# A change to a kernel

A Trainium2 kernel in raw Bass. Each change is traced through the code before it is run; then its result is given, and at the end why.

## The inputs

The reference program's inputs, by name, type and shape:

~~~text
x: float32 [3125, 128]
src: int32 [53125]
dst: int32 [53125]
edge_attr_32: float32 [53125, 32]
L0_gnn_Wq: float32 [128, 128]
L0_gnn_bq: float32 [128]
L0_gnn_Wk: float32 [128, 128]
L0_gnn_bk: float32 [128]
L0_gnn_Wv: float32 [128, 128]
L0_gnn_bv: float32 [128]
L0_gnn_We: float32 [32, 8]
L0_gnn_be: float32 [8]
L0_gnn_Wo: float32 [128, 128]
L0_gnn_bo: float32 [128]
L1_gnn_W: float32 [128, 128]
L1_gnn_b: float32 [128]
~~~

## The kernel

This version passes the check below. Parts that the changes do not touch are left out, as marked.

~~~python
from contextlib import ExitStack
import numpy as np
import concourse.bass as bass
# ... lines 4 to 9 stand in the diff
AX_X = mybir.AxisListType.X
P = 128
N = 3125
NT = 25
NPAD = NT * P
E = 53125
T = 13
GE = P * T
GROUPS = -(-E // GE)
H = 8
DH = 16
D = 128
EF = 32
C = H * (DH + 1)
# ... lines 24 to 28 left out
HI, LO = 50, 64
# ... lines 30 to 35 left out
        self.nc, self.eng, self.sem, self.base, self.k = nc, eng, sem, base, 0
    def mark(self, ins):
        self.k += 1
        ins.then_inc(self.sem, 1)
    def sync(self):
        self.eng.wait_ge(self.sem, self.base + self.k)
    def then(self, ins):
        self.mark(ins)
        self.eng.wait_ge(self.sem, self.base + self.k)
    def check(self, total):
        assert self.k == total, (self.k, total)
def wait_apart(eng, sem, value, passed):
    if not isinstance(value, int):
        value = eng.to_reg(value)
    eng.wait_ge(*passed)
    eng.wait_ge(sem, value)
# ... lines 52 to 57 stand in the diff
NN = 2
NE1 = 1
NN1 = 13
def rsqrt(link, y, v, t):
    nc_v = link.nc.vector
    link.then(nc_v.tensor_scalar(y.bitcast(I32), v.bitcast(I32), 1, None, ALU.logical_shift_right))
    link.then(nc_v.tensor_scalar(y.bitcast(I32), y.bitcast(I32), -1.0, float(0x5F3759DF), ALU.mult, ALU.add))
    for _ in range(3):
# ... lines 66 to 72 stand in the diff
    x2_tab = nc.dram_tensor("x2_tab", (NPAD, D + 1), F32, kind="Internal").ap()
    hs_tab = nc.dram_tensor("hs_tab", (NPAD, D), F32, kind="Internal").ap()
    dinv_tab = nc.dram_tensor("dinv_tab", (NPAD, 1), F32, kind="Internal").ap()
    od_tab = nc.dram_tensor("od_tab", (NPAD, 1), F32, kind="Internal").ap()
# ... lines 77 to 79 left out
    with ExitStack() as ctx:
        def sb(name, shape, dt=F32):
            return ctx.enter_context(nc.sbuf_tensor(name, shape, dt))
        def pb(name, shape, dt=F32):
            return ctx.enter_context(nc.psum_tensor(name, shape, dt))
        def sem(name):
            return ctx.enter_context(nc.semaphore(name))
        ident = sb("ident", [P, P])
        iota = sb("iota", [P, P])
        imj = sb("imj", [P, P])
# ... lines 90 to 96 left out
        be_s = sb("be_s", [1, H])
        wo_s = sb("wo_s", [P, D])
# ... lines 99 to 105 left out
        first_i = sb("first_i", [P, GROUPS], I32)
        first_f = sb("first_f", [P, GROUPS])
        base_f = sb("base_f", [P, GROUPS])
        base_i = sb("base_i", [P, GROUPS], I32)
        delta = sb("delta", [P, GROUPS])
        ofirst = sb("ofirst", [P, GROUPS])
        dloc = sb("dloc", [P, GROUPS, T])
        fwd_reset = sb("fwd_reset", [P, GROUPS, T])
        bwd_reset = sb("bwd_reset", [P, GROUPS, T])
        fwd_reset8 = sb("fwd_reset8", [P, GROUPS, H, T])
        bwd_reset8 = sb("bwd_reset8", [P, GROUPS, H, T])
# ... lines 117 to 128 left out
        xt = sb("xt", [P, NT, D + 1])
# ... lines 130 to 137 left out
        idx = sb("idx", [P, 2, T], I32)
# ... lines 139 to 141 left out
        kv = sb("kv", [P, 2, T, 2 * D])
        S = sb("S", [P, 2, T, P])
        ST = sb("ST", [P, 2, T, P])
        prod = sb("prod", [P, 2, 4, D])
# ... lines 146 to 159 left out
        shift = sb("shift", [P, 2, P])
        R = sb("R", [P, 2, C + 1])
        fb = sb("fb", [P, H])
        rden = sb("rden", [P, H])
# ... lines 164 to 172 left out
        ss_t = sb("ss_t", [P, NT])
        dinv_t = sb("dinv_t", [P, NT])
        sm = sb("sm", [P, 8, NT])
        rat = sb("rat", [P, NT])
# ... lines 177 to 188 stand in the diff
        e_query = kv[:, 0, 0, 0:D]
        e_kv = kv[:, 0, 1, :]
        e_old = kv[:, 0, 2, 0:SC]
        e_new = kv[:, 0, 3, 0:SC]
        e_prod = kv[:, 0, 4, 0:D]
        same_dst, same_src, far_dst, dst_rep, src_rep = [ST[:, 0, i, :] for i in range(5)]
        sc_rep = S[:, 0, 0:H, :]
        sc_seen = S[:, 1, 0:H, :]
        e_wv = wv[:, 0, :]
# ... lines 198 to 205 stand in the diff
        ps_s = [pb(f"ps_s{i}", [P, 512]) for i in range(2)]
        ps_b = pb("ps_b", [P, 512])
        ps_r = pb("ps_r", [P, 512])
        ps_c = pb("ps_c", [P, 512])
        ps_f = pb("ps_f", [P, 512])
        p_bias = ps_c[:, 384:384 + HT]
        p_v1 = ps_b[0:H, 128:256]
        p_c1 = ps_b[:, 256:256 + H]
        p_v2 = ps_b[0:H, 288:416]
        p_c2 = ps_b[:, 416:416 + H]
        p_rc = ps_c[:, 0:C + 1]
        p_fb = ps_c[:, 256:256 + H]
        s_in = sem("s_in")
# ... lines 219 to 238 left out
        s_tab = [sem(f"s_tab{i}") for i in range(2)]
# ... lines 240 to 287 left out
        s_b1d = sem("s_b1d")
        s_hs = sem("s_hs")
# ... lines 290 to 295 left out
        s_odl = sem("s_odl")
        s_dvst = sem("s_dvst")
        s_odw = sem("s_odw")
        s_faults = sem("s_faults")
# ... lines 300 to 305 stand in the diff
        s_agg1 = sem("s_agg1")
        s_R1 = sem("s_R1")
        s_ss1 = sem("s_ss1")
        s_zz1 = sem("s_zz1")
# ... lines 310 to 321 left out
        (s_e_blank1, s_e_init1, s_e_idx1, s_e_put1, s_e_rep1, s_e_repT1, s_e_same1, s_e_sum1, s_e_new1, s_e_own1) = (
            s_dfac, s_fac, s_facd, s_z, s_p, s_wv, s_agg, s_agg1, s_rc, s_R)
        s_e_got1 = s_g1
        (s_n_got1, s_n_z1, s_n_ss1, s_n_norm1, s_n_th1, s_n_y1, s_n_put1, s_n_own1) = (
            s_xw1[0], s_zz1, s_ss1, s_norm1, s_th1, s_y1, s_yst, s_d1)
# ... lines 327 to 332 stand in the diff
            return bank[:, i % 4 * D:(i % 4 + 1) * D]
        def known(g):
            return isinstance(g, int)
        def orderly(eng, passed):
            wait_apart(eng, s_orderly, 1, passed)
            return eng.to_reg(eng.value_load(orderly_i[0:1, 0:1], min_val=0, max_val=1))
        @block.sync
        def _(sp):
            for c in range(NT // PCH):
                rows = slice(PCH * c, PCH * c + PCH)
                sp.dma_start(xt[:, rows, 0:D], node_rows(x)[:, rows, :]).then_inc(s_xin[c], 16)
            for dst, src in ((wqkv_s[:], wqkv), (bqkv_s[:], bqkv.partition_broadcast(P)), (ident[:], ident_in)):
                sp.dma_start(dst, src).then_inc(s_w, 16)
            for dst, src in ((iota[:], iota_in), (imj[:], imj_in),
# ... lines 347 to 353 stand in the diff
            for k in range(4):
                sp.dma_start(we4[EF * k:EF * k + EF, H * k:H * k + H], we).then_inc(s_in, 16)
            for c in range(NT // PCH):
                sp.wait_ge(s_qkv, PCH * (c + 1))
                rows = slice(PCH * c, PCH * c + PCH)
                sp.dma_start(node_rows(q_tab)[:, rows, :], qkv[:, c % 2, :, 0:D]).then_inc(s_tab[c % 2], 16)
                sp.dma_start(node_rows(kv_tab)[:, rows, :], qkv[:, c % 2, :, D:3 * D]).then_inc(s_tab[c % 2], 16)
# ... lines 361 to 363 left out
            sp.dma_start(line[:], line_tab.partition_broadcast(H)).then_inc(s_line, 16)
            sp.wait_ge(s_base, 1)
            sp.wait_ge(s_tab[0], 32 * 3)
            sp.wait_ge(s_tab[1], 32 * 2)
            def base_of(g):
                return sp.value_load(base_i[0:1, g:g + 1] if known(g) else base_i[0:1, bass.ds(g, 1)],
                                     min_val=0, max_val=N - P)
            def load_edges(g, b):
                if not (known(g) and g < 2):
                    wait_apart(sp, s_bias, g - 1, (s_base, 1))
                sp.dma_start(attr_s[:, b, 0:3, :],
                             attr[bass.ds(g, 1), 0:3 * P, :].rearrange("o (k p) e -> p (o k) e", p=P)).then_inc(s_attr[b], 16)
                sp.dma_start(attr_s[0:EF, b, 3, :],
                             attr[bass.ds(g, 1), 3 * P:T * EF, :].rearrange("o p e -> p (o e)")).then_inc(s_attr[b], 16)
# ... lines 378 to 380 left out
                sp.dma_start(qwin[:, b, :], q_tab[bass.ds(w, P), :]).then_inc(s_qwin[b], 16)
            def load_nodes(g, b):
# ... lines 383 to 385 left out
                sp.dma_start(xwin[:, b, 0:D], x[bass.ds(w, P), :]).then_inc(s_xwin[b], 16)
            def store_nodes(g, b):
# ... lines 388 to 391 left out
                sp.dma_start(x2_tab[bass.ds(w, P), :], x2[:, b, :]).then_inc(s_x2st, 16)
            in_order = orderly(sp, (s_base, 1))
            with sp.If_eq(in_order, 1):
# ... lines 395 to 399 left out
                sp.dma_start(x2_tab[N:NPAD, :], zero_rows[:]).then_inc(s_pad, 16)
# ... lines 401 to 463 left out
            with sp.Else():
# ... lines 465 to 468 left out
                def node_tile(n, rows=P):
                    sp.dma_start(e_old[:, 0:D], sum_tab[bass.ds(n * P, P), :]).then_inc(s_n_got1, 16)
                    sp.dma_start(xwin[:, 0, 0:D], x2_tab[bass.ds(n * P, P), 0:D]).then_inc(s_n_got1, 16)
                    sp.dma_start(xwin[:, 0, D:D + 1], dinv_tab[bass.ds(n * P, P), :]).then_inc(s_n_got1, 16)
                    wait_apart(sp, s_n_y1, n + 1, (s_base, 1))
                    sp.dma_start(out[bass.ds(n * P, rows), :], y_out[0:rows, 0, :]).then_inc(s_n_put1, 16)
# ... lines 475 to 479 left out
        def _(pool):
            nc.gpsimd.memset(we4[:], 0.0).then_inc(s_pool0, 1)
            pool.wait_ge(s_tab[0], 32 * 3)
            pool.wait_ge(s_tab[1], 32 * 2)
            def at(j):
                return bass.IndirectOffsetOnAxis(ap=e_idx[:, j:j + 1], axis=0)
            def gather(g, b):
                wait_apart(pool, s_idx, g + 1, (s_tab[0], 32 * 3))
                if not (known(g) and g < 2):
                    wait_apart(pool, s_wv, g - 1, (s_tab[0], 32 * 3))
                for c, (t0, t1) in enumerate(CH):
                    for t in range(t0, t1):
                        pool.indirect_dma_start(out=kv[:, b, t, :], out_offset=None, in_=kv_tab,
                                                in_offset=bass.IndirectOffsetOnAxis(ap=idx[:, b, t:t + 1], axis=0))\
# ... lines 494 to 501 left out
            with pool.Else():
                pool.wait_ge(s_e_init, 16 * (NT + 1))
                with pool.Fori(0, TILES) as k:
                    wait_apart(pool, s_e_idx, 2 * k + 2, (s_tab[0], 32 * 3))
                    for i, (rows, tab, j) in enumerate(((e_query, q_tab, 0), (e_kv, kv_tab, 1), (e_old, state_tab, 0),
                                                        (e_od[:, 0:1], od_tab, 1))):
                        pool.indirect_dma_start(out=rows, out_offset=None, in_=tab, in_offset=at(j)).then_inc(s_e_got[i], 16)
                    wait_apart(pool, s_e_new, k + 1, (s_tab[0], 32 * 3))
                    pool.indirect_dma_start(out=state_tab, out_offset=at(0), in_=e_new, in_offset=None).then_inc(s_e_put[0], 16)
# ... lines 511 to 530 stand in the diff
                    wait_apart(pool, s_e_idx1, 2 * k + 2, (s_tab[0], 32 * 3))
                    pool.indirect_dma_start(out=e_kv[:, 0:D], out_offset=None, in_=hs_tab, in_offset=at(1)).then_inc(s_e_got1[0], 16)
                    pool.indirect_dma_start(out=e_old[:, 0:D], out_offset=None, in_=sum_tab, in_offset=at(0))\
                        .then_inc(s_e_got1[1], 16)
                    wait_apart(pool, s_e_new1, k + 1, (s_tab[0], 32 * 3))
                    pool.indirect_dma_start(out=sum_tab, out_offset=at(0), in_=e_new[:, 0:D], in_offset=None)\
                        .then_inc(s_e_put1, 16)
        @block.vector
        def _(dve):
# ... lines 540 to 547 left out
            def set_idx(g, b, ready):
                V.tensor_copy(idx[:, b, :], src_i[:, g, :] if known(g) else
                              src_i[:, bass.ds(g, 1), :].rearrange("p g t -> p (g t)")).then_inc(ready, 1)
# ... lines 551 to 568 left out
            def norm_tile(i):
                if i >= 4:
                    dve.wait_ge(s_xnT, i - 3)
                V.tensor_scalar(xn[:, i % 4, :], xt[:, i, 0:D], mv[:, i, 0:1], rs_a[:, i:i + 1],
                                ALU.subtract, ALU.mult).then_inc(s_xn, 1)
            def qkv_tile(i):
                c = i // PCH
                dve.wait_ge(s_qkvp, i + 1)
                if i % PCH == 0 and c >= 2:
                    dve.wait_ge(s_tab[c % 2], 32 * (c // 2))
                V.tensor_tensor(qkv[:, c % 2, i % PCH, :], ps_q[i % 2][:, 0:3 * D], bqkv_s[:],
# ... lines 580 to 586 stand in the diff
                norm_tile(i + 3)
                qkv_tile(i)
            GT3 = [P, GROUPS, T]
            pre.then(V.tensor_copy(first_f[:], first_i[:]))
            pre.then(V.tensor_scalar(base_f[:], first_f[:], float(N - P), None, ALU.min))
            V.tensor_copy(base_i[:], base_f[:]).then_inc(s_base, 1)
            pre.mark(V.memset(delta[:, 0:1], 0.0))
            pre.mark(V.tensor_tensor(delta[:, 1:], base_f[:, 1:], base_f[:, :-1], ALU.subtract))
# ... lines 595 to 600 stand in the diff
            pre.mark(V.tensor_tensor(checks[:, c1_:c2_], dst_i[:, :, 0], before_i[:], ALU.is_lt))
            pre.mark(V.scalar_tensor_tensor(out=checks[:, c2_:c3].rearrange("p (g t) -> p g t", g=GROUPS), in0=dloc[:],
# ... lines 603 to 609 stand in the diff
                    norm_tile(i + 3)
                qkv_tile(i)
                if i == 8:
                    dve.wait_ge(s_faultsT, 1)
                    pre.then(V.tensor_reduce(faults_row[:, 0:1], ps_b[0:1, 0:P], AX_X, ALU.add))
                    V.tensor_scalar(orderly_i[:], faults_row[:, 0:1], 0.5, None, ALU.is_lt).then_inc(s_orderly, 1)
            pre.mark(V.tensor_tensor(ofirst[:], first_f[:], base_f[:], ALU.subtract))
# ... lines 617 to 624 left out
            V.tensor_scalar(nloc[:], dloc[:], -1.0, None, ALU.mult).then_inc(s_nloc, 1)
# ... lines 626 to 630 left out
            def col(tile, g):
                return tile[:, g:g + 1] if known(g) else tile[:, bass.ds(g, 1)]
            def col3(tile, g):
                return (tile[:, g:g + 1, :] if known(g) else tile[:, bass.ds(g, 1), :]).rearrange("p g t -> p (g t)")
            def one_hots(g, b, used, ready, t0=0):
                if not (known(g) and g < 2):
                    dve.wait_ge(used, g - 1)
                V.tensor_scalar(shift[:, b, :], imj[:], col(delta, g), None, ALU.is_equal).then_inc(ready, 1)
                V.tensor_tensor(S[:, b, t0:T, :], col3(dloc, g)[:, t0:T].unsqueeze(2).to_broadcast([P, T - t0, P]),
                                iota[:].unsqueeze(1).to_broadcast([P, T - t0, P]), ALU.is_equal).then_inc(ready, 1)
            one_hots(0, 0, None, s_S, TA)
            dve.wait_ge(s_partT, 1)
            V.tensor_copy(part_rows[0:GROUPS, :], ps_b[0:GROUPS, 0:P]).then_inc(s_partrow, 1)
            V.tensor_copy(part_rows[GROUPS:, :], ps_b[GROUPS:2 * GROUPS, 0:P][:, ::-1]).then_inc(s_partrow, 1)
# ... lines 645 to 652 left out
            def source_one_hots(g, b):
                if not (known(g) and g < 2):
                    dve.wait_ge(s_hist, g - 1)
                for oh, part, m in ((oh_hi, hi_f, HI), (oh_lo, lo_f, LO)):
                    V.tensor_tensor(oh[:, b], col3(part, g).unsqueeze(1).to_broadcast([P, m, T]),
                                    rep_hi[:, 0:m, :], ALU.is_equal).then_inc(s_oh, 1)
            def add_counts(g):
# ... lines 660 to 662 left out
                V.tensor_tensor(od_s[:], od_s[:], ps_f[0:HI, 3 * D:3 * D + LO], ALU.add).then_inc(s_od, 1)
# ... lines 664 to 759 left out
            def step(g, b, edges=True, nodes=True, more=True, far=True):
                A = Steps(nc, dve, s_dA, NA * g)
# ... lines 762 to 830 left out
            def node_tile(n):
# ... lines 832 to 836 left out
                V.tensor_tensor(agn[:].rearrange("p (h d) -> p h d", h=H), old3[:, :, 0:DH],
                                rden[:].unsqueeze(2).to_broadcast([P, H, DH]), ALU.mult).then_inc(s_n_agn, 1)
                dve.wait_ge(s_n_o, n + 1)
                V.tensor_tensor(x2[:, 0, 0:D], ps_f[:, D:2 * D], e_kv[:, 0:D], ALU.add).then_inc(s_n_x2, 1)
                V.tensor_copy(x2[:, 0, D:D + 1], e_old[:, H + C:SC]).then_inc(s_n_x2, 1)
                st.check(NN)
            def edge_tile1(k):
# ... lines 844 to 846 left out
                V.tensor_scalar(same_dst, ps_s[0][:, 0:P], e_ids[:, 0:1], None, ALU.is_equal).then_inc(s_e_same1, 1)
# ... lines 848 to 850 left out
                V.tensor_tensor(e_new[:, 0:D], e_old[:, 0:D], ps_r[:, 0:D], ALU.add).then_inc(s_e_new1, 1)
                dve.wait_ge(s_e_put1, 16 * k + 16)
            def node_tile1(n):
# ... lines 854 to 863 left out
                V.scalar_tensor_tensor(out=y_out[:, 0, :], in0=agn[:], scalar=a_, in1=xwin[:, 0, 0:D],
                                       op0=ALU.mult, op1=ALU.add).then_inc(s_n_y1, 1)
                st.check(NN1)
            in_order = orderly(dve, (s_tab[0], 32))
            with dve.If_eq(in_order, 1):
# ... lines 869 to 874 left out
                step(GROUPS - 1, 1, more=False, far=False)
                step(GROUPS, 0, edges=False)
            with dve.Else():
# ... lines 878 to 881 left out
                V.memset(od_t[:], 0.0).then_inc(s_e_blank, 1)
                dve.wait_ge(s_e_init, 16 * (NT + 1))
                with dve.Fori(0, TILES) as k:
# ... lines 885 to 895 stand in the diff
            M_.then(V.tensor_tensor(v2[:, 1, :], xt[:, :, D], od_t[:], ALU.add))
            M_.then(V.tensor_scalar(v2[:, 1, :], v2[:, 1, :], 1.0, None, ALU.max))
            rsqrt(M_, y2[:], v2[:], t2[:])
            V.tensor_copy(dinv_t[:], y2[:, 1, :]).then_inc(s_dinv, 1)
            for i in range(NT):
                if i >= 4:
                    dve.wait_ge(s_xn2T, i - 3)
                V.tensor_scalar(xn[:, i % 4, :], xt[:, i, 0:D], mv[:, i, 0:1], y2[:, 0, i:i + 1],
                                ALU.subtract, ALU.mult).then_inc(s_xn2, 1)
# ... lines 905 to 923 left out
            M_.then(V.scalar_tensor_tensor(out=t_, in0=lnv[:], scalar=-0.5, in1=ser, op0=ALU.mult, op1=ALU.add))
            M_.then(V.scalar_tensor_tensor(out=t_, in0=nc_, scalar=SERIES_BELOW, in1=t_, op0=ALU.is_lt, op1=ALU.mult))
            M_.then(V.scalar_tensor_tensor(out=at_, in0=lnv[:], scalar=0.5, in1=t_, op0=ALU.mult, op1=ALU.add))
            M_.then(V.tensor_tensor(a_, at_, y_, ALU.mult))
            M_.then(V.tensor_tensor(a_, a_, y2[:, 1, :], ALU.mult))
            dve.wait_ge(s_h1, NT)
            for i in range(NT):
                dve.wait_ge(s_b1d, i + 1)
                V.scalar_tensor_tensor(out=hs_t[:, i, :], in0=h1_of(i), scalar=a_[:, i:i + 1], in1=b1d[:, i % 2, :],
# ... lines 933 to 949 stand in the diff
                V.tensor_tensor(nrm[:], ss[:], y_, ALU.mult).then_inc(s_norm1, 1)
                dve.wait_ge(s_th1, g + 1)
                st.then(V.tensor_scalar(a_, y_, 1e15, th[:], ALU.min, ALU.mult))
                if not (known(g) and g < 2):
                    dve.wait_ge(s_yst, 16 * (g - 1))
# ... lines 955 to 970 stand in the diff
                    edge_tile1(k)
                with dve.Fori(0, NT) as n:
                    node_tile1(n)
        @block.scalar
        def _(act):
            A = nc.scalar
            for i in range(NT):
                act.wait_ge(s_xnT, i + 1)
# ... lines 979 to 985 stand in the diff
                if 0 in chunks and not (known(g) and g < 2):
                    act.wait_ge(s_agg, g - 1)
                for c in chunks:
                    t0, t1 = CH[c]
                    for t in range(t0, t1):
                        A.activation(S[:, b, t, :], iota[:], ACT.Abs, bias=nloc[:, g, t:t + 1] if known(g) else
                                     nloc[:, bass.ds(g, 1), t:t + 1].rearrange("p g t -> p (g t)")).then_inc(s_Sab, 1)
                    act.wait_ge(s_Sab, TA * g + t1)
                    A.activation(S[:, b, t0:t1, :], S[:, b, t0:t1, :], ACT.Relu, bias=1.0, scale=-1.0).then_inc(s_Sa, 1)
            def turn_copies(g, b, chunks):
                if 0 in chunks and not (known(g) and g < 2):
                    act.wait_ge(s_qt, NCH * (g - 1))
                for c in chunks:
# ... lines 999 to 1001 left out
                    A.copy(ST[:, b, t0:t1, :].rearrange("p t e -> p (t e)"), ps_s[c % 2][:, 0:w]).then_inc(s_st, 1)
            def agg_copy(g):
# ... lines 1004 to 1006 left out
                A.copy(agT[:], ps_f[:, 0:D]).then_inc(s_agT, 1)
            def edge_part(g, b):
                act.wait_ge(s_dfac, g + 1)
                A.activation(fac[:], dfac[:], ACT.Exp).then_inc(s_fac, 1)
# ... lines 1011 to 1030 left out
            for h in range(H):
                A.copy(fwd_reset8[:, :, h, :], fwd_reset[:]).then_inc(s_reset8, 1)
                A.copy(bwd_reset8[:, :, h, :], bwd_reset[:, :, ::-1]).then_inc(s_reset8, 1)
# ... lines 1034 to 1042 left out
            with act.Else():
                with act.Fori(0, TILES) as k:
                    wait_apart(act, s_e_z, 2 * k + 2, (s_reset, 2))
                    A.activation(e_exp[:], e_exp[:], ACT.Exp).then_inc(s_e_exp, 1)
                with act.Fori(0, NT) as n:
                    wait_apart(act, s_n_agTp, n + 1, (s_reset, 2))
                    A.copy(agT[:], ps_f[:, 0:D]).then_inc(s_n_agT, 1)
            for i in range(NT):
# ... lines 1051 to 1053 left out
                A.activation(hT[:, i % 2, :], turned[i % 2][:, 0:D], ACT.Relu).then_inc(s_h2T, 1)
            act.wait_ge(s_dinv, 1)
            for i in range(2):
                A.activation(b1d[:, i, :], b1_s[:], ACT.Copy, scale=dinv_t[:, i:i + 1]).then_inc(s_b1d, 1)
            act.wait_ge(s_nc, 1)
            A.activation(lnv[:], rat[:], ACT.Ln, bias=1.0).then_inc(s_ln, 1)
            for i in range(2, NT):
                act.wait_ge(s_hs, i - 1)
                A.activation(b1d[:, i % 2, :], b1_s[:], ACT.Copy, scale=dinv_t[:, i:i + 1]).then_inc(s_b1d, 1)
            def norm_part(g):
                act.wait_ge(s_zz1, g + 1)
# ... lines 1065 to 1076 stand in the diff
                    A.activation(hsq[:, 0, :], agn[:], ACT.Square, accum_out=ss[:]).then_inc(s_n_ss1, 1)
                    wait_apart(act, s_n_norm1, n + 1, (s_reset, 2))
                    A.activation(th[:], nrm[:], ACT.Tanh).then_inc(s_n_th1, 1)
        @block.tensor
        def _(pe):
            M = nc.tensor
            pe.wait_ge(s_w, 16 * 3)
            def turn_tile(i):
# ... lines 1085 to 1087 left out
                M.transpose(ps_s[i % 2][:, 0:D], xn[:, i % 4, :], ident[:]).then_inc(s_xnT, 1)
            turn_tile(0)
            for i in range(NT):
                if i + 1 < NT:
                    turn_tile(i + 1)
                pe.wait_ge(s_hT, i + 1)
                if i >= 2:
# ... lines 1095 to 1101 stand in the diff
            M.transpose(ps_b[0:2 * GROUPS, 0:P], part_reset[:].rearrange("p k g -> p (k g)"), ident[:]).then_inc(s_partT, 1)
            def turn(g, b, chunks):
                for c in chunks:
# ... lines 1105 to 1109 left out
                    if not (known(g) and g == 0 and c < 2):
                        pe.wait_ge(s_st, NCH * g + c - 1)
                    for t in range(t0, t1):
                        mm = M.transpose(ps_s[c % 2][:, (t - t0) * P:(t - t0 + 1) * P], S[:, b, t, :], ident[:])
                    mm.then_inc(s_stp, 1)
            def bias(g, b, parts):
                if 0 in parts:
# ... lines 1117 to 1119 left out
                    pe.wait_ge(s_attr[b], 32 * ((g - b) // 2 + 1) if known(g) else (g + (2 - b)) * 16)
                for k in parts:
                    r, w = (P, 4 * H) if k < 3 else (EF, H)
                    mm = M.matmul(p_bias[:, 4 * H * k:4 * H * k + w], attr_s[0:r, b, k, :], we4[0:r, 0:w],
                                  start=False, stop=k == 3)
                if 3 in parts:
                    mm.then_inc(s_bias, 1)
            def query(g, b, chunks):
                if 0 in chunks:
                    pe.wait_ge(s_qwin[b], 16 * ((g - b) // 2 + 1) if known(g) else (g + (2 - b)) * 8)
                for c in chunks:
# ... lines 1131 to 1134 left out
                    for t in range(t0, t1):
                        mm = M.matmul(ps_q[c % 2][:, (t - t0) * D:(t - t0 + 1) * D], ST[:, b, t, :], qwin[:, b, :],
                                      start=True, stop=True)
                    mm.then_inc(s_qt, 1)
            def window_sums(g, b, bias_read=True):
                pe.wait_ge(s_wv, g + 1)
                for t in range(T):
                    mm = M.matmul(ps_r[:, 0:C + 1], S[:, b, t, :], wv[:, t, :], start=(t == 0), stop=(t == T - 1))
                mm.then_inc(s_agg, 1)
# ... lines 1144 to 1149 left out
                M.matmul(p_fb, isf[:], facd[:], start=True, stop=True).then_inc(s_rc, 1)
            def step(g, b, edges=True, nodes=True, more=True):
# ... lines 1152 to 1155 left out
                if edges:
# ... lines 1157 to 1159 left out
                    for t in range(T):
                        mm = M.matmul(ps_f[0:HI, 3 * D:3 * D + LO], oh_hi[:, b, :, t], oh_lo[:, b, :, t],
# ... lines 1162 to 1180 left out
                if nodes:
# ... lines 1182 to 1185 left out
                    M.matmul(ps_f[:, D:2 * D], agT[:], wo_s[:], start=False, stop=True).then_inc(s_o, 1)
# ... lines 1187 to 1204 left out
            with pe.Else():
                past = (s_part, 1)
                with pe.Fori(0, TILES) as k:
                    wait_apart(pe, s_e_rep, 2 * k + 2, past)
                    M.transpose(ps_s[0][:, 0:P], dst_rep, ident[:])
                    M.transpose(ps_s[0][:, P:2 * P], src_rep, ident[:]).then_inc(s_e_repT, 1)
                    wait_apart(pe, s_e_attr, 16 * k + 16, past)
                    M.matmul(ps_b[:, 0:H], ones_row[:], be_s[:], start=True, stop=False)
                    M.matmul(ps_b[:, 0:H], e_attr, we4[0:EF, 0:H], start=False, stop=True).then_inc(s_e_bias, 1)
                    wait_apart(pe, s_e_sc, k + 1, past)
                    for h in range(H):
                        mm = M.transpose(ps_q[h // 4][:, h % 4 * P:(h % 4 + 1) * P], sc_rep[:, h, :], ident[:])
                    mm.then_inc(s_e_scT, 1)
                    wait_apart(pe, s_e_wv, 2 * k + 2, past)
                    M.matmul(ps_r[:, 0:C + 1], same_dst, e_wv, start=True, stop=True)
                    M.matmul(ps_r[:, C + 1:C + 2], same_src, e_wv[:, C:C + 1], start=True, stop=True).then_inc(s_e_sum, 1)
                with pe.Fori(0, NT) as n:
                    wait_apart(pe, s_n_agn, n + 1, past)
                    M.transpose(ps_f[:, 0:D], agn[:], ident[:]).then_inc(s_n_agTp, 1)
                    wait_apart(pe, s_n_agT, n + 1, past)
                    M.matmul(ps_f[:, D:2 * D], ones_row[:], bo_s[:], start=True, stop=False)
                    M.matmul(ps_f[:, D:2 * D], agT[:], wo_s[:], start=False, stop=True).then_inc(s_n_o, 1)
            def turn_node(i):
# ... lines 1228 to 1230 left out
                M.transpose(turned[i % 2][:, 0:D], xn[:, i % 4, :], ident[:]).then_inc(s_xn2T, 1)
            turn_node(0)
            for i in range(NT):
                if i + 1 < NT:
# ... lines 1235 to 1254 stand in the diff
                    M.transpose(ps_s[0][:, 0:P], dst_rep, ident[:]).then_inc(s_e_repT1, 1)
                    wait_apart(pe, s_e_same1, k + 1, past)
                    wait_apart(pe, s_e_got1[0], 16 * k + 16, past)
                    M.matmul(ps_r[:, 0:D], same_dst, e_kv[:, 0:D], start=True, stop=True).then_inc(s_e_sum1, 1)
def kernel(**inputs):
    import concourse.bacc as _bacc
    from concourse.bass_utils import run_bass_kernel_spmd as _run
    a = {k: np.ascontiguousarray(v) for k, v in inputs.items()}
    def filled(v, rows, value=0):
        full = np.full((rows,) + v.shape[1:], value, v.dtype)
        full[:len(v)] = v
# ... lines 1266 to 1271 stand in the diff
    before = np.concatenate([np.full(1, -1, np.int32), runs[:-1, T - 1]]).reshape(GROUPS, P).T
    after = np.concatenate([runs[1:, 0], np.full(1, -1, np.int32)]).reshape(GROUPS, P).T
    attr = filled(a["edge_attr_32"], GROUPS * GE).reshape(GROUPS, P, T * EF).transpose(0, 2, 1)
    rows, cols = np.indices((P, P)).astype(np.float32)
    ins = {
        "x": filled(a["x"], NPAD),
        "src_t": lanes(src).reshape(P, GROUPS * T),
# ... lines 1279 to 1284 stand in the diff
        "we": a["L0_gnn_We"], "be": a["L0_gnn_be"][None, :],
        "wo": a["L0_gnn_Wo"], "bo": a["L0_gnn_bo"][None, :],
        "w1t": a["L1_gnn_W"].T, "b1": a["L1_gnn_b"][None, :],
        "ident_in": np.eye(P, dtype=np.float32), "iota_in": cols, "imj_in": rows - cols,
# ... lines 1289 to 1293 left out
    out = nc.dram_tensor("out", (N, D), F32, kind="ExternalOutput").ap()
    build(nc, out=out, **aps)
    r = _run(nc, [{f"in_{k}": v for k, v in ins.items()}], core_ids=[0])
    return r.results[0]["out"]
~~~

## The check

Each version is built for the chip and then run in the instruction-level simulator with its race detector on. The run must end, and the outputs must be finite and agree with the reference within bounds. A version can fail by a data race, a semaphore race, a deadlock, NaN or inf, wrong values, a read of memory that it has not written, or a refusal by the build. The simulator fills memory that was never written with NaN and refuses most reads of bytes that still belong to an earlier tile.

## Change 1, to the kernel above

~~~diff
--- before.py
+++ after.py
@@ -4,6 +4,7 @@
 from concourse import mybir
 F32 = mybir.dt.float32
 BF16 = mybir.dt.bfloat16
+F16 = mybir.dt.float16
 I32 = mybir.dt.int32
 ALU = mybir.AluOpType
 ACT = mybir.ActivationFunctionType
@@ -52,6 +53,10 @@
 NA = 11
 NB = 5
 N1 = 13
+DG = GROUPS // 2
+W = 16
+BANKS = [(0, 4), (4, 8), (8, 12), (12, 16), (16, 20), (20, 24), (24, NT)]
+ROUND = 12582912.0
 SC = H + C + 1
 TILES = GROUPS * T
 NE = 14
@@ -66,7 +71,7 @@
         link.then(nc_v.tensor_tensor(t, y, y, ALU.mult))
         link.then(nc_v.scalar_tensor_tensor(out=t, in0=t, scalar=-0.5, in1=v, op0=ALU.mult, op1=ALU.mult))
         link.then(nc_v.scalar_tensor_tensor(out=y, in0=t, scalar=1.5, in1=y, op0=ALU.add, op1=ALU.mult))
-def build(nc, x, src_t, dst_t, dst_before, dst_after, dst_first, attr, wqkv, bqkv, we, be, wo, bo, w1t, b1,
+def build(nc, x, src_t, dst_t, dst_before, dst_after, dst_first, dst_run, src_run, run_first, attr, wqkv, bqkv, we, be, wo, bo, w1t, b1,
           ident_in, iota_in, imj_in, out):
     q_tab = nc.dram_tensor("q_tab", (NPAD, D), F32, kind="Internal").ap()
     kv_tab = nc.dram_tensor("kv_tab", (NPAD, 2 * D), F32, kind="Internal").ap()
@@ -177,12 +182,31 @@
         lnv = sb("lnv", [P, NT])
         b1d = sb("b1d", [P, 2, D])
         hs_t = qkv[:].rearrange("p a c d -> p (a c d)")[:, 0:NT * D].rearrange("p (n d) -> p n d", d=D)
-        y_out = sb("y_out", [P, 2, D])
+        y_out = b1d
         ss = sb("ss", [P, 1])
         sm1 = sb("sm1", [P, 4])
         th = sb("th", [P, 1])
         nrm = sb("nrm", [P, 1])
-        checks = prod[:].rearrange("p a t d -> p (a t d)")[:, 0:2 * GROUPS * T + GROUPS + 2]
+        src_run_i = sb("src_run_i", [P, DG, T], I32)
+        run_row = sb("run_row", [P, DG, T])
+        run_base_i = sb("run_base_i", [P, DG, T], I32)
+        def place(tile, at, n=DG * T):
+            return tile[:, at * DG * T:at * DG * T + n]
+        def runs(words):
+            return words.rearrange("p (g t) -> p g t", g=DG)
+        early = S[:, 1].rearrange("p t e -> p (t e)")
+        run_first_i = runs(place(early, 0)).bitcast(I32)
+        dst_run_i = runs(place(early, 1)).bitcast(I32)
+        run_base = runs(place(early, 2))
+        late = bwd_reset8[:].rearrange("p g h t -> p (g h t)")
+        src_hi = runs(place(late, 0))
+        src_key = runs(place(late, 1))
+        iota_key = place(late, 2, NT * W // 2).bitcast(F16)
+        zeros_b = place(late, 3, 256)[0:1, :].bitcast(BF16)
+        oh_key = ST[:].rearrange("p a t e -> p (a t e)").bitcast(BF16)[:, 0:T * NT * W].rearrange("p (t k) -> p t k", t=T)
+        oh_node = fwd_reset8[:].rearrange("p g h t -> p (g h t)").bitcast(BF16)[:, 0:T * P].rearrange("p (t k) -> p t k", t=T)
+        counts = xt[:, :, 0:D]
+        checks = S[:, 0].rearrange("p t e -> p (t e)")[:, 0:2 * GROUPS * T + GROUPS + 2 + DG * T]
         faults = sb("faults", [P, 1])
         faults_row = sb("faults_row", [1, P])
         orderly_i = sb("orderly_i", [1, 1], I32)
@@ -198,8 +222,7 @@
         e_attr = attr_s[0:EF, 0, 3, :]
         e_idx = sb("e_idx", [P, 2], I32)
         e_ids = sb("e_ids", [P, 2])
-        e_sc = sb("e_sc", [P, H])
-        e_max = sb("e_max", [P, H])
+        e_sc, e_max = fb, rden
         e_exp = sb("e_exp", [P, 2, H])
         e_od = sb("e_od", [P, 2])
         ps_q = [pb(f"ps_q{i}", [P, 512]) for i in range(2)]
@@ -300,6 +323,10 @@
         s_faultsT = sem("s_faultsT")
         s_orderly = sem("s_orderly")
         s_idx1 = sem("s_idx1")
+        s_shift1 = sem("s_shift1")
+        s_ohr = sem("s_ohr")
+        s_cnt = sem("s_cnt")
+        s_cntc = sem("s_cntc")
         s_xw1 = [sem(f"s_xw1{i}") for i in range(2)]
         s_g1 = [sem(f"s_g1{i}") for i in range(2)]
         s_S1 = sem("s_S1")
@@ -327,6 +354,7 @@
         block = ctx.enter_context(nc.Block())
         def node_rows(tab):
             return tab.rearrange("(p n) d -> p n d", n=NT)
+        count_banks = [ps_q[0], ps_q[1], ps_s[0], ps_s[1], ps_b, ps_c, ps_f]
         turned = [ps_f, ps_c]
         def h1_of(i):
             bank = [ps_q[0], ps_q[1], ps_s[0], ps_s[1], ps_b, ps_r, turned[1]][i // 4]
@@ -347,7 +375,11 @@
                              (dst_i[:].rearrange("p g t -> p (g t)"), dst_t),
                              (src_i[:].rearrange("p g t -> p (g t)"), src_t),
                              (before_i[:], dst_before), (after_i[:], dst_after),
-                             (first_i[:], dst_first.partition_broadcast(P)), (be_s[:], be), (wo_s[:], wo),
+                             (first_i[:], dst_first.partition_broadcast(P)),
+                             (dst_run_i, dst_run.rearrange("p (g t) -> p g t", g=DG)),
+                             (src_run_i[:].rearrange("p g t -> p (g t)"), src_run),
+                             (place(early, 0).bitcast(I32), run_first.partition_broadcast(P)),
+                             (be_s[:], be), (wo_s[:], wo),
                              (bo_s[:], bo), (w1_s[:], w1t), (b1_s[:], b1.partition_broadcast(P))):
                 sp.dma_start(dst, src).then_inc(s_in, 16)
             sp.wait_ge(s_pool0, 1)
@@ -511,20 +543,20 @@
                     pool.indirect_dma_start(out=od_tab, out_offset=at(1), in_=e_od[:, 1:2], in_offset=None)\
                         .then_inc(s_e_put[1], 16)
             pool.wait_ge(s_hsst, 16 * (NT // PCH))
-            def gather1(g, b):
-                wait_apart(pool, s_idx1, g + 1, (s_tab[0], 32 * 3))
-                if not (known(g) and g < 2):
-                    wait_apart(pool, s_agg1, g - 1, (s_tab[0], 32 * 3))
+            def gather1(n, j):
+                wait_apart(pool, s_idx1, n + 1, (s_tab[0], 32 * 3))
+                if not (known(n) and n < 2):
+                    wait_apart(pool, s_agg1, 2 * n - 2, (s_tab[0], 32 * 3))
                 for t in range(T):
-                    pool.indirect_dma_start(out=kv[:, b, t, 0:D], out_offset=None, in_=hs_tab,
-                                            in_offset=bass.IndirectOffsetOnAxis(ap=idx[:, b, t:t + 1], axis=0))\
-                        .then_inc(s_g1[b], 16)
+                    pool.indirect_dma_start(out=kv[:, j, t, 0:D], out_offset=None, in_=hs_tab,
+                                            in_offset=bass.IndirectOffsetOnAxis(ap=idx[:, j, t:t + 1], axis=0))\
+                        .then_inc(s_g1[j], 16)
             with pool.If_eq(in_order, 1):
                 gather1(0, 0)
                 gather1(1, 1)
-                with pool.Fori(1, GROUPS // 2) as n:
-                    gather1(2 * n, 0)
-                    gather1(2 * n + 1, 1)
+                with pool.Fori(1, DG // 2) as m:
+                    gather1(2 * m, 0)
+                    gather1(2 * m + 1, 1)
             with pool.Else():
                 pool.wait_ge(s_e_init1, 16 * NT)
                 with pool.Fori(0, TILES) as k:
@@ -580,7 +612,7 @@
                                 ALU.add).then_inc(s_qkv, 1)
             for i in range(3):
                 norm_tile(i)
-            dve.wait_ge(s_in, 16 * 16)
+            dve.wait_ge(s_in, 16 * 19)
             set_idx(0, 0, s_idx)
             set_idx(1, 1, s_idx)
             for i in range(3):
@@ -595,6 +627,13 @@
             pre.mark(V.tensor_tensor(dloc[:], dst_i[:], base_f[:].unsqueeze(2).to_broadcast(GT3), ALU.subtract))
             pre.sync()
             pre.then(V.tensor_scalar(fwd_mask[:], dst_i[:], float(N), None, ALU.is_lt))
+            pre.mark(V.tensor_tensor(run_base, run_first_i, base_f[:, ::2].unsqueeze(2).to_broadcast([P, DG, T]),
+                                     ALU.subtract))
+            pre.then(V.tensor_tensor(run_row[:], dst_run_i, base_f[:, ::2].unsqueeze(2).to_broadcast([P, DG, T]),
+                                     ALU.subtract))
+            pre.then(V.tensor_scalar(run_base, run_base, float(P - W), None, ALU.min))
+            pre.mark(V.tensor_copy(run_base_i[:], run_base))
+            pre.then(V.tensor_tensor(run_row[:], run_row[:], run_base, ALU.subtract))
             c0, c1_, c2_, c3 = 0, GROUPS * (T - 1), GROUPS * T, 2 * GROUPS * T
             pre.mark(V.tensor_tensor(checks[:, c0:c1_].rearrange("p (g t) -> p g t", g=GROUPS),
                                      dst_i[:, :, 1:], dst_i[:, :, :-1], ALU.is_lt))
@@ -603,7 +642,10 @@
                                             scalar=float(P - 1), in1=fwd_mask[:], op0=ALU.is_gt, op1=ALU.mult))
             pre.mark(V.tensor_scalar(checks[:, c3:c3 + GROUPS], delta[:], float(P), None, ALU.is_gt))
             pre.mark(V.tensor_scalar(checks[:, c3 + GROUPS:c3 + GROUPS + 1], base_f[:, 0:1], 0.0, None, ALU.is_gt))
-            pre.then(V.tensor_scalar(checks[:, c3 + GROUPS + 1:], base_f[:, GROUPS - 1:], float(N - P), None, ALU.is_lt))
+            c4 = c3 + GROUPS + 2
+            pre.mark(V.tensor_scalar(checks[:, c4:].rearrange("p (g t) -> p g t", g=DG), run_row[:], float(W - 1), None,
+                                     ALU.is_gt))
+            pre.then(V.tensor_scalar(checks[:, c3 + GROUPS + 1:c4], base_f[:, GROUPS - 1:], float(N - P), None, ALU.is_lt))
             V.tensor_reduce(faults[:], checks, AX_X, ALU.add).then_inc(s_faults, 1)
             for i in range(3, NT):
                 if i + 3 < NT:
@@ -885,11 +927,20 @@
                     edge_tile(k)
                 with dve.Fori(0, NT) as n:
                     node_tile(n)
-            set_idx(0, 0, s_idx1)
-            set_idx(1, 1, s_idx1)
-            one_hots(0, 0, None, s_S1)
-            one_hots(1, 1, None, s_S1)
             M_ = Steps(nc, dve, s_dM, 0)
+            set_idx(1, 0, s_idx1)
+            set_idx(3, 1, s_idx1)
+            M_.then(V.tensor_scalar(src_hi, src_run_i[:], -(NT // 2), 1.0 / NT, ALU.add, ALU.mult))
+            M_.then(V.tensor_scalar(src_hi, src_hi, ROUND, None, ALU.add))
+            M_.then(V.tensor_scalar(src_hi, src_hi, ROUND, None, ALU.subtract))
+            M_.then(V.scalar_tensor_tensor(out=src_key, in0=src_hi, scalar=-float(NT), in1=src_run_i[:],
+                                           op0=ALU.mult, op1=ALU.add))
+            M_.then(V.scalar_tensor_tensor(out=src_key, in0=src_key, scalar=float(W), in1=run_row[:],
+                                           op0=ALU.mult, op1=ALU.add))
+            for k in range(0, NT * W, P):
+                w = min(P, NT * W - k)
+                M_.mark(V.tensor_scalar(iota_key[:, k:k + w], iota[:, 0:w], float(k), None, ALU.add))
+            M_.then(V.memset(zeros_b, 0.0))
             stats(M_, s_x2l)
             dve.wait_ge(s_odl, 16)
             M_.mark(V.tensor_scalar(v2[:, 0, :], mv[:, :, 1], EPS_LN, None, ALU.add))
@@ -933,17 +984,35 @@
                                        op0=ALU.mult, op1=ALU.add).then_inc(s_hs, 1)
             V.memset(R[:, 1, :], 0.0).then_inc(s_R1, 1)
             v_, y_, t_, a_ = [sm1[:, i:i + 1] for i in range(4)]
-            def out_rows(g, b, more=True):
+            def shift1(g, b):
+                if not (known(g) and g < 2):
+                    dve.wait_ge(s_agg1, g - 1)
+                V.tensor_scalar(shift[:, b, :], imj[:], col(delta, g), None, ALU.is_equal).then_inc(s_shift1, 1)
+            def one_hots1(n, j):
+                V.tensor_tensor(S[:, j], col3(dloc, 2 * n + 1).unsqueeze(2).to_broadcast([P, T, P]),
+                                iota[:].unsqueeze(1).to_broadcast([P, T, P]), ALU.is_equal).then_inc(s_S1, 1)
+            def run_one_hots(n):
+                if not (known(n) and n == 0):
+                    dve.wait_ge(s_cnt, n)
+                for t in range(T):
+                    V.tensor_scalar(oh_key[:, t, :], iota_key, run_col(src_key, n, t), None, ALU.is_equal).then_inc(s_ohr, 1)
+                    V.tensor_scalar(oh_node[:, t, :], iota[:], run_col(src_hi, n, t), None, ALU.is_equal).then_inc(s_ohr, 1)
+            def run_col(tile, n, t):
+                flat_ = tile.rearrange("p g t -> p (g t)")
+                return flat_[:, n * T + t:n * T + t + 1] if known(n) else flat_[:, bass.ds(n * T + t, 1)]
+            def out_rows(g, b, n=None, j=None, more=True, far=True):
                 st = Steps(nc, dve, s_d1, N1 * g)
                 dve.wait_ge(s_agg1, g + 1)
-                V.tensor_copy(R[:, b, 0:D], [ps_r, ps_c][b][:, 0:D]).then_inc(s_R1, 1)
+                V.tensor_copy(R[:, b, 0:D], ps_r[:, 0:D]).then_inc(s_R1, 1)
                 dve.wait_ge(s_R1, g + 2)
-                dve.wait_ge(s_xw1[b], 32 * ((g - b) // 2 + 1) if known(g) else (g + (2 - b)) * 16)
+                dve.wait_ge(s_xw1[b], 16 * (g + 2 - b))
                 V.tensor_scalar(agn[:], R[:, b, 0:D], xwin[:, b, D:D + 1], None, ALU.mult).then_inc(s_zz1, 1)
                 if more:
-                    one_hots(g + 2, b, s_agg1, s_S1)
-                    dve.wait_ge(s_g1[b], 16 * T * ((g - b) // 2 + 1) if known(g) else (g + (2 - b)) * (8 * T))
-                    set_idx(g + 2, b, s_idx1)
+                    shift1(g + 2, b)
+                if n is not None and far:
+                    one_hots1(n + 2, j)
+                    dve.wait_ge(s_g1[j], 8 * T * (n + 2 - j))
+                    set_idx(2 * n + 5, j, s_idx1)
                 dve.wait_ge(s_ss1, g + 1)
                 st.then(V.tensor_scalar(v_, ss[:], 1e-30, None, ALU.max))
                 rsqrt(st, y_, v_, t_)
@@ -955,16 +1024,25 @@
                 V.scalar_tensor_tensor(out=y_out[:, b, :], in0=agn[:], scalar=a_, in1=xwin[:, b, 0:D],
                                        op0=ALU.mult, op1=ALU.add).then_inc(s_y1, 1)
                 st.check(N1)
+            def pair(n, j, more=True, far=True):
+                if more:
+                    run_one_hots(n + 1)
+                out_rows(2 * n, 0, more=more)
+                out_rows(2 * n + 1, 1, n, j, more=more, far=far)
             with dve.If_eq(in_order, 1):
-                out_rows(0, 0)
-                out_rows(1, 1)
-                with dve.Fori(1, GROUPS // 2 - 1) as n:
-                    out_rows(2 * n, 0)
-                    out_rows(2 * n + 1, 1)
-                out_rows(GROUPS - 2, 0, more=False)
-                out_rows(GROUPS - 1, 1, more=False)
+                run_one_hots(0)
+                shift1(0, 0)
+                shift1(1, 1)
+                one_hots1(0, 0)
+                one_hots1(1, 1)
+                pair(0, 0)
+                pair(1, 1)
+                with dve.Fori(1, DG // 2 - 1) as m:
+                    pair(2 * m, 0)
+                    pair(2 * m + 1, 1)
+                pair(DG - 2, 0, far=False)
+                pair(DG - 1, 1, more=False, far=False)
             with dve.Else():
-                dve.wait_ge(s_S1, 4)
                 V.memset(e_new, 0.0).then_inc(s_e_blank1, 1)
                 dve.wait_ge(s_e_init1, 16 * NT)
                 with dve.Fori(0, TILES) as k:
@@ -979,7 +1057,7 @@
                 if i >= 2:
                     act.wait_ge(s_qkvp, i - 1)
                 A.activation(hT[:, i % 2, :], ps_s[i % 2][:, 0:D], ACT.Relu).then_inc(s_hT, 1)
-            act.wait_ge(s_in, 16 * 16)
+            act.wait_ge(s_in, 16 * 19)
             for t in range(T):
                 A.copy(be_r[:, t, :], be_s[:]).then_inc(s_ber, 1)
             def one_hots(g, b, chunks):
@@ -1065,12 +1143,20 @@
                 A.activation(hsq[:, 0, :], agn[:], ACT.Square, accum_out=ss[:]).then_inc(s_ss1, 1)
                 act.wait_ge(s_norm1, g + 1)
                 A.activation(th[:], nrm[:], ACT.Tanh).then_inc(s_th1, 1)
+            def count_copies(n):
+                act.wait_ge(s_cnt, n + 1)
+                if not (known(n) and n == 0):
+                    act.wait_ge(s_agg1, 2 * n - 1)
+                for (h0, h1), bank in zip(BANKS, count_banks):
+                    A.copy(counts[:, h0:h1, :], bank[:, 0:(h1 - h0) * P].rearrange("p (h e) -> p h e", e=P)).then_inc(s_cntc, 1)
             with act.If_eq(in_order, 1):
-                norm_part(0)
-                norm_part(1)
-                with act.Fori(1, GROUPS // 2) as n:
+                count_copies(0)
+                with act.Fori(0, DG - 1) as n:
                     norm_part(2 * n)
+                    count_copies(n + 1)
                     norm_part(2 * n + 1)
+                norm_part(GROUPS - 2)
+                norm_part(GROUPS - 1)
             with act.Else():
                 with act.Fori(0, NT) as n:
                     wait_apart(act, s_n_z1, n + 1, (s_reset, 2))
@@ -1095,7 +1181,7 @@
                     pe.wait_ge(s_qkv, i - 1)
                 M.matmul(ps_q[i % 2][:, 0:3 * D], hT[:, i % 2, :], wqkv_s[:], start=True, stop=True).then_inc(s_qkvp, 1)
                 if i == 6:
-                    pe.wait_ge(s_in, 16 * 16)
+                    pe.wait_ge(s_in, 16 * 19)
                     pe.wait_ge(s_faults, 1)
                     M.transpose(ps_b[0:1, 0:P], faults[:], ident[:]).then_inc(s_faultsT, 1)
             pe.wait_ge(s_part, 1)
@@ -1235,20 +1321,53 @@
                     turn_node(i + 1)
                 pe.wait_ge(s_h2T, i + 1)
                 M.matmul(h1_of(i), hT[:, i % 2, :], w1_s[:], start=True, stop=True).then_inc(s_h1, 1)
-            def sums(g, b):
-                pe.wait_ge(s_S1, 2 * g + 2)
-                pe.wait_ge(s_g1[b], 16 * T * ((g - b) // 2 + 1) if known(g) else (g + (2 - b)) * (8 * T))
-                bank = [ps_r, ps_c][b]
+            def count(n):
+                if not (known(n) and n == 0):
+                    pe.wait_ge(s_cntc, len(BANKS) * n)
+                for (h0, h1), bank in zip(BANKS, count_banks):
+                    M.matmul(bank[:, 0:(h1 - h0) * P], zeros_b[:, 0:P], zeros_b[:, 0:(h1 - h0) * P], start=True, stop=False)
                 for t in range(T):
-                    M.matmul(bank[:, 0:D], S[:, b, t, :], kv[:, b, t, 0:D], start=(t == 0), stop=False)
-                pe.wait_ge(s_R1, g + 1)
-                M.matmul(bank[:, 0:D], shift[:, b, :], R[:, 1 - b, 0:D], start=False, stop=True).then_inc(s_agg1, 1)
+                    if t % 4 == 0:
+                        pe.wait_ge(s_ohr, 2 * T * n + 2 * min(t + 4, T))
+                    c = n * T + t
+                    row = pe.value_load(run_base_i[:].rearrange("p g t -> p (g t)")[0:1, c:c + 1] if known(n) else
+                                        run_base_i[:].rearrange("p g t -> p (g t)")[0:1, bass.ds(c, 1)],
+                                        min_val=0, max_val=P - W)
+                    for (h0, h1), bank in zip(BANKS, count_banks):
+                        mm = M.matmul(bank[:, 0:(h1 - h0) * P].rearrange("p (h e) -> p h e", e=P)[:, :, bass.ds(row, W)],
+                                      oh_node[:, t, :], oh_key[:, t, h0 * W:h1 * W], start=False, stop=t == T - 1)
+                mm.then_inc(s_cnt, 1)
+            def carried(g, b):
+                pe.wait_ge(s_shift1, g + 1)
+                M.matmul(ps_r[:, 0:D], shift[:, b, :], R[:, 1 - b, 0:D], start=False, stop=True).then_inc(s_agg1, 1)
+            def counted_sums(n):
+                pe.wait_ge(s_cntc, len(BANKS) * (n + 1))
+                pe.wait_ge(s_R1, 2 * n + 1)
+                for i in range(NT):
+                    M.matmul(ps_r[:, 0:D], counts[:, i, :], hs_t[:, i, :], start=(i == 0), stop=False)
+                carried(2 * n, 0)
+            def gathered_sums(n, j):
+                pe.wait_ge(s_S1, n + 1)
+                pe.wait_ge(s_g1[j], 8 * T * (n + 2 - j))
+                pe.wait_ge(s_R1, 2 * n + 2)
+                for t in range(T):
+                    M.matmul(ps_r[:, 0:D], S[:, j, t, :], kv[:, j, t, 0:D], start=(t == 0), stop=False)
+                carried(2 * n + 1, 1)
+            def pair(n, j, more=True):
+                counted_sums(n)
+                if more:
+                    count(n + 1)
+                gathered_sums(n, j)
             with pe.If_eq(in_order, 1):
-                sums(0, 0)
-                sums(1, 1)
-                with pe.Fori(1, GROUPS // 2) as n:
-                    sums(2 * n, 0)
-                    sums(2 * n + 1, 1)
+                count(0)
+                pe.wait_ge(s_hs, NT)
+                pair(0, 0)
+                pair(1, 1)
+                with pe.Fori(1, DG // 2 - 1) as m:
+                    pair(2 * m, 0)
+                    pair(2 * m + 1, 1)
+                pair(DG - 2, 0)
+                pair(DG - 1, 1, more=False)
             with pe.Else():
                 with pe.Fori(0, TILES) as k:
                     wait_apart(pe, s_e_rep1, 2 * k + 2, past)
@@ -1266,6 +1385,8 @@
         return full
     def lanes(v):
         return v.reshape(GROUPS, P, T).transpose(1, 0, 2)
+    def in_runs(v):
+        return v.reshape(DG, 2, T, P)[:, 0]
     src = filled(a["src"], GROUPS * GE, N)
     dst = filled(a["dst"], GROUPS * GE, N)
     runs = dst.reshape(GROUPS * P, T)
@@ -1279,6 +1400,9 @@
         "dst_t": lanes(dst).reshape(P, GROUPS * T),
         "dst_before": before, "dst_after": after,
         "dst_first": dst[::GE][None, :],
+        "dst_run": in_runs(dst).transpose(2, 0, 1).reshape(P, DG * T),
+        "src_run": in_runs(src).transpose(2, 0, 1).reshape(P, DG * T),
+        "run_first": in_runs(dst)[:, :, 0].reshape(1, DG * T),
         "attr": attr,
         "wqkv": np.concatenate([a["L0_gnn_Wq"], a["L0_gnn_Wk"], a["L0_gnn_Wv"]], axis=1),
         "bqkv": np.concatenate([a["L0_gnn_bq"], a["L0_gnn_bk"], a["L0_gnn_bv"]])[None, :],
~~~

### Trace

1. Hunks in order.
 - F16, DG=16, W=16, BANKS (seven column ranges), ROUND. GROUPS = ceil(53125/1664) = 32.
 - `build` gains `dst_run, src_run, run_first`.
 - SBUF: `y_out = b1d`; new `src_run_i`, `run_row`, `run_base_i`; views of `S`, `bwd_reset8`, `ST`, `fwd_reset8`, `xt`; `checks` moves from `prod` to `S[:, 0]`.
 - `e_sc, e_max = fb, rden`.
 - Semaphores `s_shift1`, `s_ohr`, `s_cnt`, `s_cntc`; `count_banks` lists ps_q[0..1], ps_s[0..1], ps_b, ps_c, ps_f.
 - Three more DMAs on `s_in`; its waits become 16*19.
 - Pool: `gather1(n, j)` for odd groups only.
 - DVE: run bases, a further check, keys, iota, zeros, then `shift1`, `one_hots1`, `run_one_hots`, `out_rows`, `pair`.
 - ACT: `count_copies`. PE: `count`, `counted_sums`, `gathered_sums`, `pair`.
 - Host: `in_runs` arrays.

2. `s_in`: the list had iota, imj, dst, src, before, after, first, be, wo, bo, w1, b1, which is 12, plus four `we4` DMAs = 16. Three more give 19, matching all three printed waits.

3. View sizes. `early` is 1664 words and uses 3*208 = 624. `checks` needs 832+34+208 = 1074 of 1664. `late` is 3328 words; the last view ends at 624+256 = 880, and `iota_key` takes words 416 to 616. `oh_key` needs 13*400 = 5200 of 6656 bf16 words; `oh_node` needs 1664 of 6656. The views of one tile do not overlap. Net SBUF growth is 3*832 - 1024 - 64 = 1408 bytes; the total cannot be formed.

4. Can `checks` in `S[:, 0]` meet the first one-hots? The reduce raises `s_faults`, PE transposes after it, and DVE waits `s_faultsT` at i == 8, before `nloc` is written. DVE's one-hots come later in that stream and ACT's one-hots read `nloc`. `early` in `S[:, 1]` is last read in the `pre.then` that forms `run_row`. These close.

5. Arithmetic. `src_hi` rounds (src-12)/25 with ROUND, which gives floor(src/25); the remainder picks the column of `counts`, and `hs_t[:, i, :]` holds node p*25+i at partition p, consistent with `node_rows`. The key is lo*16+row, at most 399, exact in F16. The 123 padding edges all lie in group 31, odd, so `in_runs` never takes them and the new check does not fire on them. A run wider than 16 nodes only sends the input to the Else branch.

6. Gathers. Pool fills kv slot j for n with `s_agg1 >= 2n-2`. Slot j was last read for group 2(n-2)+1 = 2n-3, whose increment makes 2n-2. `s_g1[j]` wait 104*(n+2-j): n=0 gives 208 = 16*13, n=1 with j=1 gives 208, n=2 gives 416. `set_idx(2n+5, j)` prepares n+2. The Fori gives n = 2..13; n=13 prepares 15, the last. Pool's Fori ends at n=15. All agree.

7. `ps_r`, `R`, `shift`. `counted_sums(n)` waits `s_R1 >= 2n+1`: the memset plus 2n copies, so group 2n-1 was copied out of `ps_r`. `gathered_sums` waits 2n+2. `shift1(g+2)` waits `s_agg1 >= g+1`, so `carried(g)` has finished with that slot. For g=30 the value is 29+... corrected: `shift1(30)` waits 29, which `carried(28)` supplies. The one remaining bank is guarded.

8. Count banks between trips. `count(n)` waits `s_cntc >= 7n`, all copies of n-1; `count_copies(n)` waits `s_cnt >= n+1` and `s_agg1 >= 2n-1`, so `counts` was consumed by group 2n-2. `run_one_hots(n)` waits `s_cnt >= n`, so the old one-hots were read. The later trips hold; n == 0 is the case in which both waits of PE and DVE are skipped.

9. What do the banks hold at `count(0)`? `h1_of(i)` places the 25 layer-1 products in ps_q[0], ps_q[1], ps_s[0], ps_s[1], ps_b, ps_r and ps_c. The PE loop ends with `M.matmul(h1_of(i), hT[:, i % 2, :], w1_s[:], start=True, stop=True).then_inc(s_h1, 1)`. DVE reads them afterwards: `dve.wait_ge(s_h1, NT)`, then 25 times `V.scalar_tensor_tensor(out=hs_t[:, i, :], in0=h1_of(i), ...).then_inc(s_hs, 1)`.

10. Does PE wait for those reads before overwriting? The branch opens with `count(0)` and only then has `pe.wait_ge(s_hs, NT)`. Within `count(0)` the `s_cntc` wait is skipped, and the first instructions are `M.matmul(bank[:, 0:(h1 - h0) * P], zeros_b[:, 0:P], ..., start=True, stop=False)` over all seven banks. The first wait, on `s_ohr`, stands after them at t == 0. So once the 25th h1 matmul is issued, PE writes zeros to ps_q[0] and five more banks with h1 in them.

11. Could another chain close it? DVE's first hs read needs `s_h1 >= 25`, and that comes from the very matmul that PE issues just ahead of the zeros; PE's last earlier wait is `s_h2T >= 25`, which concerns ACT's copy of `hT`. Neither is downstream of a `s_hs` increment. In the old code `sums` began with waits on `s_S1` and `s_g1`; the gather read `hs_tab`, itself stored after `s_hs`, and it wrote only ps_r and ps_c. That indirect guard is gone for these banks. The page on PSUM in the Trainium skill says that a TensorE write and a VectorE read of one bank and quadrant at once are a collision, which the hardware neither arbitrates nor stalls. Here nothing orders the pair, so the race detector has a direct case; h1 would also be zeroed before use.

12. Remaining places. `zeros_b` is written on DVE before `xn`, which PE transposes after, so it is initialised. `y_out` in `b1d`: its first write follows `s_agg1`, which follows PE's `s_hs` wait, so all b1d reads are done. `ST` and `fwd_reset8` are overwritten after layer 0 ended. bf16 one-hots are both operands of the count matmul, and the 64-column output fits one bank.

13. Ranking: the unordered overwrite of the h1 banks is met on every in-order run, at the first instructions of `count(0)`, before any output is compared. Wrong values would be the consequence of the same fault, after the race. No printed line suggests an earlier refusal by the build. The forecast is a data race on PSUM between PE's zeroing matmuls and DVE's hs reads.

Verdict before the run: it fails with a data race (chance of passing: 4 in 100).

### Result

The version failed with a data race.

~~~text
PsumBankConflict: PSUM bank conflict (core 0): DVE READ(ps_q0) and the earlier PE WRITE(ps_q0) both use PSUM bank 0, partitions 0-31, and nothing orders them: the earlier instruction is PE instruction #2215 and engine DVE is only synchronized with PE instructions through #2214.
Prior Instruction I-5608 :  PE Matmult out=[dt.float32@ps_q0_set:[[512, 128], [1, 512]]] in=[dt.bfloat16@bwd_reset8_set+1248:[[6656, 1], [1, 512]], dt.bfloat16@bwd_reset8_set+1248:[[6656, 1], [1, 128]]] start_tensor_calc=True stop_tensor_calc=False tile_size=(32, 128) tile_position=(0, 0) 
Current Instruction I-2581 : DVE TensorScalarPtr wait:S[s_b1d]>=1 out=[dt.float32@qkv_set:[[3840, 128], [1, 128]]] in=[dt.float32@ps_q0_set:[[512, 128], [1, 128]], dt.float32@sm_set+175:[[200, 128], [1, 1]], dt.float32@b1d_set:[[256, 128], [1, 128]]] op0=AluOpType.mult reverse0=False op1=AluOpType.add reverse1=False apply_transpose=False is_tensor_scalar_addr=False is_scalar_tensor_tensor=True is_tensor_tensor_scan=False negate_second_output=False  update:S[s_hs]++1
~~~

## Trying a fix

Step 10 of the trace found it. PE instruction #2215 is the first zeroing matmul of `count(0)`, on `ps_q0`. DVE, synchronized only through #2214, still reads h1 there in I-2581, which raises `s_hs`. PE has to wait for all those reads before the first zeroing matmul.

~~~diff
--- before.py
+++ after.py
@@ -1360,6 +1360,6 @@
                 gathered_sums(n, j)
             with pe.If_eq(in_order, 1):
+                pe.wait_ge(s_hs, NT)
                 count(0)
-                pe.wait_ge(s_hs, NT)
                 pair(0, 0)
                 pair(1, 1)
~~~

The wait for 25 increments of `s_hs` now stands ahead of every write to the seven count banks, so all h1 reads are over. It adds no cycle: DVE makes the `hs_t` rows before `run_one_hots(0)` and needs nothing from `count(0)` for them. The counts of the later trips agree. The risk left is a second fault behind the first, in the column offsets read at run time or in left-out lines. Chance of passing: 84 in 100.

The patched version passed the check.

The run confirms that the wait closes the race on the h1 banks and that no second fault shows in the check; the patched version was not run on a chip. The patch cures the fault and keeps the whole change. It gives up only the overlap of the first seven zeroing matmuls with the hs reads, since the matmuls after them already wait on `s_ohr`, which DVE raises after those reads.

## Why change 1 failed

The rule that decides is the checker's, stated in the message: two engines' accesses to one bank and the same partitions need an order. The code adds that the zeros destroy live data.

A chip is at risk too (not run): hs rows could be built from zeros, or the accesses could collide.

Before the change, `sums` was protected by its `s_g1` waits, which followed the gathers from `hs_tab`.

The trace in hindsight. The forecast of a data race was right. Step 10 decided it, and it holds: `count(0)` stands before the `s_hs` wait and its first writes precede every wait inside it. Steps 9 and 11 supplied the reads and the missing chain.

Three steps leaned on lines not printed. Step 4 takes it that ACT waits for `nloc` before its one-hots. Step 11 takes it that the store to `hs_tab` waits on `s_hs`. Step 12 takes it that `turn_node` waits for `xn`, and that layer 0 has ended before `ST` and `fwd_reset8` are rewritten.

The passing run of the patched version shows, for the simulator and the input it ran, no fault in the reuse of `ST`, `fwd_reset8` and `b1d`, in the counts or in the semaphore values. The trace named no second fault, and none appeared.

To carry over. When a change gives PSUM banks a new use, check the first trip, where the loop's own guards are skipped: the first write of the new use, whatever its flags, must be ordered after the other engines' accesses to the old contents, by a wait of its own or through a chain of waits. A wait placed after that write does not protect it.
